# A change to a kernel

A Trainium2 kernel in raw Bass. Each change is traced through the code before it is run; then its result is given, and at the end why.

## The inputs

From the reference program:

~~~python
kernel_name = 'mk_xattn_ffn_d1_seqx_r8_4c5127'
~~~

The reference program's inputs, by name, type and shape:

~~~text
x: float32 [32, 64, 256]
ctx_2048: float32 [32, 64, 256]
L0_xattn_ln_w: float32 [256]
L0_xattn_ln_b: float32 [256]
L0_xattn_wq: float32 [2048, 256]
L0_xattn_wq_scale: float32 []
L0_xattn_q_in_scale: float32 [256]
L0_xattn_wqx: float32 [2048, 256]
L0_xattn_wqx_scale: float32 []
L0_xattn_qx_in_scale: float32 [256]
L0_xattn_wk: float32 [1024, 256]
L0_xattn_wk_scale: float32 []
L0_xattn_k_in_scale: float32 [256]
L0_xattn_wv: float32 [1024, 256]
L0_xattn_wv_scale: float32 []
L0_xattn_v_in_scale: float32 [256]
L0_xattn_w_kv_x: float32 [2048, 256]
L0_xattn_qln_w: float32 [128]
L0_xattn_qln_b: float32 [128]
L0_xattn_kln_w: float32 [128]
L0_xattn_kln_b: float32 [128]
L0_xattn_qxln_w: float32 [128]
L0_xattn_qxln_b: float32 [128]
L0_xattn_kxln_w: float32 [128]
L0_xattn_kxln_b: float32 [128]
L0_xattn_wproj: float32 [256, 4096]
L0_xattn_proj_w_scale: float32 []
L0_xattn_proj_in_scale: float32 []
L0_xattn_proj_smooth: float32 [4096]
L0_ffn_router_w: float32 [256, 8]
L0_ffn_w1: float32 [8, 256, 1024]
L0_ffn_w2: float32 [8, 512, 256]
L0_ffn_w_gate: float32 [256, 1024]
L0_ffn_w_up: float32 [256, 1024]
L0_ffn_w_down: float32 [1024, 256]
~~~

## The kernel

This version passes the check below. Parts that the changes do not touch are left out, as marked.

~~~python
from contextlib import ExitStack
import concourse.bass as bass
from concourse import mybir
F32 = mybir.dt.float32
F16 = mybir.dt.float16
BF16 = mybir.dt.bfloat16
U16 = mybir.dt.uint16
U32 = mybir.dt.uint32
I32 = mybir.dt.int32
ALU = mybir.AluOpType
ACT = mybir.ActivationFunctionType
AX = mybir.AxisListType
RADD = bass.bass_isa.ReduceOp.add
RMAX = bass.bass_isa.ReduceOp.max
P = 128
B, S, H = 32, 64, 256
T = B * S
NT = T // P
KT = H // P
D = 128
NH, G = 16, 8
HPG = NH // G
BANK = 512
HC = BANK // D
NK, NQ, NV = G // HC, NH // HC, G // HC
NN = 3
GU = 4
NG = 2 * (NK + NQ + NV)
KP = 2 * NH
EPS = 1e-5
SCALE = float(D) ** -0.5
FP8_MAX = 448.0
DOWN = 2.0 ** -8
MAGIC = 1.5 * 2.0 ** 30
EXPONENT = 0x7F800000
E, F, SF = 8, 512, 1024
FK = F // P
ET = (2 * T + E * (P - 1)) // P
TURN = 4
CODE = 8
NJ = 3 + 2 * E
PIECE = 1024
NPC = 6 + 3 * E
ROW = 2 * H + 4
XS = 2.0 ** 8
WTOP = 2.0 ** 12
CA = 2.0 ** 5
AC = CA / (WTOP * XS)
YU = 1 / (CA * WTOP)
CTOP = 2.0 ** 13
TINY = 2.0 ** -60
ROOT_UP = 2.0 ** 64
C_LNW, C_LNB, C_INS, C_HLN, C_SMOOTH, C_WS, C_PROJ = 0, 2, 4, 12, 20, 52, 56
NCOL = 58
JQ, JQX, JK, JV = 0, 1, 2, 3
HLN_Q, HLN_QX, HLN_K, HLN_KX = 0, 1, 2, 3
def build(nc, x, ctxT, cols, w_all, wprojT,
# ... lines 58 to 60 left out
    with ExitStack() as top:
        def sb(name, shape, dt, stack=top, side=None):
            return stack.enter_context(nc.sbuf_tensor(name, shape, dt, side=side))
        def bank(name, stack=top):
            return stack.enter_context(nc.psum_tensor(name, [P, BANK], F32))
        def sem(name):
            return top.enter_context(nc.semaphore(name))
# ... lines 68 to 73 left out
        xbuf = nc.dram_tensor("xbuf", [ET * P, ROW // 2], U32, kind="Internal").ap()
# ... lines 75 to 82 left out
        rowbuf = nc.dram_tensor("rowbuf", [P, NT, H], U32, kind="Internal").ap()
# ... lines 84 to 94 left out
        RING = 2
        xq_all = sb("xq", [P, RING, KT, 4, P], F16, attn)
        KB = NG // 2
# ... lines 98 to 107 left out
        names = ("share_set aT_done aTh_done aTl_done wst_in1 wst_in0 cscaled w16_in0 "
# ... lines 109 to 116 left out
                 "wsc_step wsc_done wh_done al_done x2_done us_done sg_done ah_done ys_done "
                 "gu_done ysb_done gT_done y_out gl_done ea_done eh_done eal_done ey_done gh_done esg_done "
                 "eah_done units_done unit_step x_out counts_read ctx_2048 pos_done wjob_done "
                 "wsq_done wtot_done nst_in wst_in2 x ln_step mv_done rstd_done x_in0 x_in1 x_in2 x_in3 n3_pool rw16_done row_out rows_in codes_set xg_in0 xg_in1 xg_in2 xg_in3").split()
        s = {n: sem(n) for n in names}
        def after(eng, name, count):
            if not (isinstance(count, int) and count <= 0):
                eng.wait_ge(s[name], count)
        def flat(ap):
            return ap.rearrange("p a b -> p (a b)")
        def row(ap, i):
            return flat(ap[:, bass.ds(i, 1), :])
        banks = top.enter_context(ExitStack())
        with ExitStack() as ph:
# ... lines 131 to 181 left out
            def rows16(ap):
                return ap.rearrange("p (h i) -> p h i", i=H)
            def ring(t):
                return t % RING
# ... lines 186 to 191 left out
            CTX = ((0, 1), (1, 4), (4, 8), (8, 12), (12, NT))
            def ctx_part(ap, n):
                a, b = CTX[n]
                return ap[:, a:b, :, :].rearrange("p t k c -> p (t k c)")
            def ctx_source(n):
                a, b = CTX[n]
                return cstage[:, a * KT * P:b * KT * P]
            b_w = (b_o[0], b_o[1], b_acc)
            b_sum = b_pt
            ORDER = ((0, 1, 2, 3),) * 4
            PARTS = (JK, JQ, JV, JQX)
            PAIR = ((0, 0), (0, 1), (1, 0), (1, 1), (0, 2), (0, 3), (1, 2), (1, 3))
            SLOTS = PAIR + tuple((t, r) for t in range(2, NT) for r in range(4))
            UNITS = tuple((g, n) for g in (0, 1) for n in range(8)) \
                + tuple((g, n) for group in ((2, 3, 4, 5), (0, 1, 6, 7)) for g in (2, 3) for n in group)
            PREP = 7
            ROWS = -5
            SHARED_SLOT = 57
            def group_of(g, m):
                return 8 * (g // 2) + ((g % 2) if m == 0 else 6 + g % 2 if m == 3 else 1 + 2 * (g % 2) + m)
            def is_wide(g, m):
                return g >= 2 and m in (0, 3)
            def wide_index(g, m):
                return 2 * (g - 2) + m // 3
            def group_rows(g, m):
                return w_all[group_of(g, m), :, :].rearrange("d (h i) -> d h i", i=H)
            def unit_number(g, m, k):
                return UNITS.index((g, 2 * ORDER[g].index(m) + k))
            def place16(g, m):
                if g == 0:
                    return w16[m], "w16_in%d" % m, 16
                if g == 1:
                    return v16[m], "v16_in%d" % m, 16
                n = 2 * (g - 2) + m - 1
                return w16[n], "w16_in%d" % n, 32
            def wide(ap, n):
                return ap.unsqueeze(2).to_broadcast([P, ap.shape[1], n])
            def row_slot(t, part):
                return SLOTS.index((t, 3)) + 2 + part + (1 if t == 0 and part == 2 else 0)
# ... lines 231 to 247 left out
            def store_rows(sp, t):
                sp.wait_ge(s["xn_done"], t + 1)
                sp.dma_start(rowbuf[:, t, :], xr[:, :].bitcast(U32)).then_inc(s["row_out"], 16)
# ... lines 251 to 314 left out
            def pe_scores(pe, N):
                r = SLOTS[N][1]
                pe.wait_ge(s["tev_done"], NN * N + NN)
                after(pe, "sub_done", N)
                for g in range(GU):
                    for b in range(2):
                        last = pe.matmul(b_sc[:, (g * 2 + b) * S:(g * 2 + b + 1) * S], qT[:, r % 2, g * 2 + b, :],
                                         kT[:, r % 2, g, b * S:(b + 1) * S], start=True, stop=True)
                last.then_inc(s["sc_done"], 1)
# ... lines 324 to 370 left out
            def out_sum(t):
                return b_acc[:, H:2 * H] if t == 1 else b_acc[:, 0:H]
# ... lines 373 to 389 left out
            def act_square(c):
                def step(act, N):
                    r = SLOTS[N][1]
                    m = NN * N + c
                    act.wait_ge(s["proj_done"], 4 * N + c + 1)
                    after(act, "ssq_done", m - 1)
                    act.activation(sq[:, m % 2, :], b_pj[c % 2][:, :], ACT.Square).then_inc(s["sq_done"], 1)
                return step
# ... lines 398 to 423 left out
            def act_exp(act, N):
                r = SLOTS[N][1]
                act.wait_ge(s["sub_done"], N + 1)
                act.activation(flat(prob[:, r % 2, :, :]), flat(prob[:, r % 2, :, :]), ACT.Exp, scale=SCALE)\
                    .then_inc(s["exp_done"], 1)
            def act_weight_squares(act, N):
                n = N // 2
                if N % 2 == 0 or n >= NPC:
                    return
                act.wait_ge(s["nst_in"], 16 * n + 16)
                act.activation(nst[:, :], nst[:, :], ACT.Square, accum_out=wsum[:, n:n + 1])\
                    .then_inc(s["wsq_done"], 1)
            def act_rows(act, t, part):
                if part == 1:
                    act.wait_ge(s["n3_pool"], t + 1)
                    after(act, "t3_done", t)
                    after(act, "row_out", 16 * t)
                    act.activation(xr[:, 0:H], n3, ACT.Copy, scale=XS).then_inc(s["xnh_done"], 1)
                if part == 2:
                    act.wait_ge(s["t3_done"], t + 1)
                    act.activation(xhl[:, :, :, bass.ts(t, P)], b_t[:, :, :, :], ACT.Copy).then_inc(s["xh_done"], 1)
            def act_ptev(act, N):
                r = SLOTS[N][1]
                act.wait_ge(s["pt_done"], N + 1)
                after(act, "pv_done", N - 1)
                act.activation(flat(probT[:, r % 2, :, :]), b_pt[:, :], ACT.Copy).then_inc(s["ptev_done"], 1)
            def dve_squares(c):
                def step(dve, N):
                    r = SLOTS[N][1]
                    m = NN * N + c
                    dve.wait_ge(s["sq_done"], m + 1)
                    after(dve, "rs_done", 2 * N - 2)
                    dve.tensor_reduce(ssq[:, r % 2, c, :], sq[:, m % 2, :].rearrange("p (a b) -> p a b", b=D),
                                      axis=AX.X, op=ALU.add).then_inc(s["ssq_done"], 1)
                return step
            def dve_norm(c):
                def step(dve, N):
                    r = SLOTS[N][1]
                    m = NN * N + c
                    dve.wait_ge(s["rs_done"], 2 * N + (1 if c == 0 else 2))
                    dve.wait_ge(s["raw_done"], 4 * N + c + 1)
                    after(dve, "t_done", m - NN + 1)
                    dve.tensor_tensor(nrm[:, c, :].rearrange("p (a b) -> p a b", b=D),
                                      raw[:, r % 2, c, :].rearrange("p (a b) -> p a b", b=D),
                                      wide(rstd[:, r % 2, c, :], D), ALU.mult).then_inc(s["norm_done"], 1)
                return step
            def dve_max(dve, N):
                r = SLOTS[N][1]
                sc = b_sc[:, :].rearrange("p (a b) -> p a b", b=S)
                dve.wait_ge(s["sc_done"], N + 1)
                dve.tensor_reduce(mx[:, r % 2, :], sc, axis=AX.X, op=ALU.max).then_inc(s["mx_done"], 1)
            def dve_sub(dve, N):
                r = SLOTS[N][1]
                sc = b_sc[:, :].rearrange("p (a b) -> p a b", b=S)
                dve.wait_ge(s["mx_done"], N + 1)
                after(dve, "pt_done", N - 1)
                dve.tensor_tensor(prob[:, r % 2, :, :], sc, wide(mx[:, r % 2, :], S), ALU.subtract)\
                    .then_inc(s["sub_done"], 1)
            def dve_sum(dve, N):
                r = SLOTS[N][1]
                dve.wait_ge(s["exp_done"], N + 1)
                dve.tensor_reduce(sm[:, r % 2, :], prob[:, r % 2, :, :], axis=AX.X, op=ALU.add).then_inc(s["sum_done"], 1)
            def dve_recip(dve, N):
                r = SLOTS[N][1]
                dve.wait_ge(s["sum_done"], N + 1)
                dve.reciprocal(rc[:, r % 2, :], sm[:, r % 2, :]).then_inc(s["rc_done"], 1)
            def dve_prob(dve, N):
                r = SLOTS[N][1]
                dve.wait_ge(s["rc_done"], N + 1)
                dve.tensor_tensor(prob[:, r % 2, :, :], prob[:, r % 2, :, :], wide(rc[:, r % 2, :], S), ALU.mult)\
                    .then_inc(s["pn_done"], 1)
# ... lines 495 to 504 left out
            def dve_clip(dve, N):
                r = SLOTS[N][1]
                dve.wait_ge(s["cev_done"], N + 1)
                after(dve, "po_done", N - 1)
                dve.tensor_scalar(flat(catq[:, r % 2, :, :]), flat(cat16[:, :, :]), FP8_MAX * DOWN, -FP8_MAX * DOWN,
                                  ALU.min, ALU.max).then_inc(s["clip_done"], 1)
            def dve_round(dve, N):
                dst = flat(catq[:, SLOTS[N][1] % 2, :, :]).bitcast(U16)
                dve.wait_ge(s["clip_done"], N + 1)
                dve.tensor_scalar(dst, dst, MAGIC, MAGIC, ALU.add, ALU.subtract).then_inc(s["catq_done"], 1)
            def dve_residual(dve, N):
                i, r = SLOTS[N]
                if r != 3:
                    return
                dve.wait_ge(s["po_done"], N + 1)
                xi = flat(x_sb[:, bass.ds(i, 1), :])
                dve.scalar_tensor_tensor(xi, out_sum(i), cout[:, 0:1], xi, ALU.mult, ALU.add)\
                    .then_inc(s["x1_done"], 1)
            def dve_stats(dve, N):
                i, r = SLOTS[N]
                if r == 3:
                    dve.wait_ge(s["x1_done"], i + 1)
                    after(dve, "mv3_done", i)
                    dve.bn_stats(st3[:, :], row(x_sb, i)).then_inc(s["st3_done"], 1)
            def dve_rows(dve, t, part):
                if part == 0:
                    dve.wait_ge(s["st3_done"], t + 1)
                    after(dve, "n3_pool", t)
                    dve.bn_aggr(mv3[:, :], st3[:, :]).then_inc(s["mv3_done"], 1)
                if part == 1:
                    dve.wait_ge(s["xnh_done"], t + 1)
                    dve.scalar_tensor_tensor(xr[:, H:2 * H], n3, XS, xr[:, 0:H], ALU.mult, ALU.subtract)\
                        .then_inc(s["xn_done"], 1)
            def pe_token_T(pe, t, part):
                if part:
                    return
                pe.wait_ge(s["n2_done"], t + 1)
                after(pe, "ptev_done", 4 * t - PREP + 1)
                for k in range(KT):
                    last = pe.transpose(b_pt[:, k * P:(k + 1) * P], n2[:, k * P:(k + 1) * P], ident[:, :])
                last.then_inc(s["tr_done"], 1)
            def act_token(act, t, part):
                if part:
                    return
                act.wait_ge(s["tr_done"], t + 1)
                after(act, "y_done", 4 * t)
                for k in range(KT):
                    act.activation(lnT[:, k, :], b_pt[:, k * P:(k + 1) * P], ACT.Identity,
                                   scale=col[:, C_LNW + k:C_LNW + k + 1], bias=col[:, C_LNB + k:C_LNB + k + 1])\
                        .then_inc(s["lnt_done"], 1)
            def act_token_scaled(act, t, part):
                j = PARTS[part]
                if part == 0:
                    act.wait_ge(s["lnt_done"], KT * t + KT)
                after(act, "q16_done", 4 * t + part - 1)
                for k in range(KT):
                    last = act.activation(y16[:, part % 2, k, :], lnT[:, k, :], ACT.Copy, scale=rin[:, j, k:k + 1])
                last.then_inc(s["y_done"], 1)
# ... lines 563 to 577 left out
            def dve_token_norm(dve, t, part):
                if part:
                    return
                after(dve, "tr_done", t)
                dve.tensor_scalar(n2[:, :], row(x_sb, t), mv[:, bass.ds(t, 1), 0], rstd12[:, bass.ds(t, 1)],
                                  ALU.subtract, ALU.mult).then_inc(s["n2_done"], 1)
            def dve_quantize(dve, t, part):
                M = 4 * t + part
                dst = xq_all[:, ring(t), :, PARTS[part], :]
                dve.wait_ge(s["y_done"], M + 1)
                dve.tensor_scalar(dst, y16[:, part % 2, :, :], FP8_MAX * DOWN, -FP8_MAX * DOWN, ALU.min, ALU.max)\
                    .then_inc(s["q16_done"], 1)
                dve.wait_ge(s["q16_done"], M + 1)
                bits = dst.bitcast(U16)
                dve.tensor_scalar(bits, bits, MAGIC, MAGIC, ALU.add, ALU.subtract).then_inc(s["xq_done"], 1)
# ... lines 593 to 645 left out
                def context_sums():
                    pe.wait_ge(s["csum_done"], 1)
                    pe.matmul(b_sum[:, 4:7], ones[:, :], csum[:, :], start=True, stop=True).then_inc(s["ctot_done"], 1)
                def shared_sums():
                    pe.wait_ge(s["wjob_done"], 1)
                    pe.wait_ge(s["ptev_done"], SHARED_SLOT + 1)
                    pe.matmul(b_sum[:, 0:3], ones[:, :], wjob[:, 0:3], start=True, stop=True).then_inc(s["wtot_done"], 1)
# ... lines 653 to 715 left out
                def router_squares():
                    act.wait_ge(s["rw_in"], 16)
                    act.activation(rwsq[:, :], flat(rw[:, :, :]), ACT.Square, accum_out=sqsum[:, 8:9])\
                        .then_inc(s["wsq4_done"], 1)
                def context_high(n):
                    act.wait_ge(s["wscale_done"], 2)
                    act.activation(ctx_part(ctxh, n), ctx_source(n), ACT.Copy, scale=nsc[:, 1:2]).then_inc(s["ctxh_done"], 1)
# ... lines 723 to 820 left out
                def statistics(c):
                    dve.wait_ge(s[f"x_in{c}"], 16)
                    for t in range(4 * c, 4 * c + 4):
                        after(dve, "mv_done", t - 3)
                        dve.bn_stats(st1[:, t % 4, :], x_sb[:, t, :]).then_inc(s["st_done"], 1)
                    for t in range(4 * c, 4 * c + 4):
                        dve.wait_ge(s["st_done"], t + 1)
                        dve.bn_aggr(mv[:, t, :], st1[:, t % 4, :]).then_inc(s["mv_done"], 1)
                def low(g, *units):
                    for n in units:
                        m, k = ORDER[g][n // 2], n % 2
                        gi, u = group_of(g, m), UNITS.index((g, n))
                        dve.wait_ge(s["whi_done"], u + 1)
                        dve.scalar_tensor_tensor(w_lo[gi // KB][:, k, bass.ts(gi % KB, BANK)], b_w[u % len(b_w)][:, :],
                                                 wscale[:, k, bass.ds(gi, 1)], w_hi[gi // KB][:, k, bass.ts(gi % KB, BANK)],
                                                 ALU.mult, ALU.subtract).then_inc(s["wlo_done"], 1)
                def context_scale():
                    dve.wait_ge(s["wsq4_done"], 9)
                    for n in range(2):
                        dve.tensor_reduce(csum[:, n:n + 1], sqsum[:, 4 - 4 * n:8 - 4 * n], axis=AX.X, op=ALU.add)
                    dve.tensor_copy(csum[:, 2:3], sqsum[:, 8:9]).then_inc(s["csum_done"], 1)
# ... lines 842 to 863 left out
                def router_weights():
                    dve.tensor_scalar(us[:, 4:5], npow[:, 2:3], 1 / (CTOP * XS), None, ALU.mult).then_inc(s["us_done"], 1)
                    dve.tensor_scalar(rw16[:, :, 0:E], rw[:, :, :], nsc[:, 2:3], None, ALU.mult).then_inc(s["ctx_step"], 1)
                    dve.wait_ge(s["ctx_step"], 8)
                    dve.scalar_tensor_tensor(rw16[:, :, E:2 * E], rw[:, :, :], nsc[:, 2:3], rw16[:, :, 0:E],
                                             ALU.mult, ALU.subtract).then_inc(s["rw16_done"], 1)
                def shared_scales():
                    dve.wait_ge(s["wsq_done"], 6)
                    dve.tensor_tensor(wjob[:, 0:2], wsum[:, 0:2], wsum[:, 2:4], ALU.add)
                    dve.tensor_tensor(wjob[:, 2:3], wsum[:, 4:5], wsum[:, 5:6], ALU.add).then_inc(s["wjob_done"], 1)
                def shared_scales_end():
                    dve_scale_chain(dve, 0, slice(0, 3), b_sum[:, 0:3])
                    dve.tensor_scalar(us[:, 0:1], upow[:, 0:1], 1 / (WTOP * XS), None, ALU.mult).then_inc(s["us_done"], 1)
                    dve.tensor_scalar(us[:, 1:2], ainv[:, 0:1], AC, None, ALU.mult).then_inc(s["us_done"], 1)
                    dve.tensor_tensor(us[:, 3:4], upow[:, 0:1], upow[:, 1:2], ALU.mult).then_inc(s["us_done"], 1)
                    dve.wait_ge(s["us_done"], 4)
                    dve.scalar_tensor_tensor(us[:, 2:3], us[:, 3:4], YU, upow[:, 2:3], ALU.mult, ALU.mult)\
                        .then_inc(s["us_done"], 1)
                def context_low(n):
                    dve.wait_ge(s["ctxh_done"], n + 1)
                    dve.scalar_tensor_tensor(ctx_part(ctxl, n), ctx_source(n), nsc[:, 1:2], ctx_part(ctxh, n),
                                             ALU.mult, ALU.subtract).then_inc(s["ctxl_done"], 1)
# ... lines 886 to 943 left out
                    (SHARED_SLOT - 1, "tokens"): shared_scales, (SHARED_SLOT + 1, "token norm"): shared_scales_end,
                    **tail,
                })
            def attention_gpsimd(pool):
                def load16(g, m):
                    w, name, _ = place16(g, m)
                    pool.dma_start(w, group_rows(g, m)).then_inc(s[name], 16)
                def token_rstd(c):
                    at = slice(4 * c, 4 * c + 4)
                    pool.wait_ge(s["mv_done"], 4 * c + 4)
                    pool.tensor_scalar(var12[:, at], mv[:, at, 1], 1.0 + EPS, EPS * EPS, ALU.mult, ALU.add)\
                        .then_inc(s["ln_step"], 1)
                    pool.wait_ge(s["ln_step"], c + 1)
                    pool.tensor_tensor(rstd12[:, at], var12[:, at], neghalf[:, at], ALU.pow).then_inc(s["rstd_done"], 1)
                def output_weights(r):
                    pool.wait_ge(s["ctxl_done"], r + 2)
                    n = GU * HPG
                    pool.dma_start(wproj[:, r * n:(r + 1) * n, :],
                                   wprojT.rearrange("p (k n) -> p k n", n=H)[:, r * n:(r + 1) * n, :])\
                        .then_inc(s[f"wproj_in{r}"], 16)
                pool.memset(ones[:, :], 1.0).then_inc(s["sum_ones"], 1)
                load16(0, 0)
                load16(0, 1)
                pool.memset(cmat[:, :], -1.0 / D)
                pool.memset(ident[:, :], 0.0).then_inc(s["consts"], 1)
                pool.wait_ge(s["consts"], 1)
                pool.affine_select(out=ident[:, :], in_=ident[:, :], compare_op=ALU.not_equal, fill=1.0, base=0,
                                   pattern=[[-1, P]], channel_multiplier=1)
                pool.affine_select(out=cmat[:, :], in_=cmat[:, :], compare_op=ALU.not_equal, fill=1.0 - 1.0 / D, base=0,
                                   pattern=[[-1, P]], channel_multiplier=1).then_inc(s["consts"], 1)
                pool.memset(epsc[:, :], EPS)
                pool.memset(neghalf[:, :], -0.5).then_inc(s["consts"], 1)
                load16(0, 2)
                load16(0, 3)
                pool.wait_ge(s["consts"], 3)
                token_rstd(0)
                for m in range(4):
                    load16(1, m)
                for g in (2, 3):
                    for m in (1, 2):
                        pool.wait_ge(s["wc_done"], unit_number(0, 2 * (g - 2) + m - 1, KT - 1) + 1)
                        load16(g, m)
                pool.memset(zero[:, :], 0.0).then_inc(s["zero_set"], 1)
                pool.wait_ge(s["zero_set"], 1)
                pool.iota(zero[:, 2 * H:2 * H + 2].bitcast(I32), pattern=[[0, 1]], base=T, channel_multiplier=1)\
                    .then_inc(s["zero_set"], 1)
                run_slots(pool, [(3, pool_rstd(0)), (3, pool_rstd(1)), (ROWS, pool_rows)],
                          {1: lambda: (token_rstd(1), output_weights(0)), 2: lambda: output_weights(1), 3: lambda: output_weights(2), 4: lambda: (output_weights(3), token_rstd(2), token_rstd(3))}, {})
        attn.close()
        moe = top.enter_context(ExitStack())
        pos = sb("pos", [P, 2, NT], U32, moe)
        ecode = sb("ecode", [P, -(-ET // CODE)], I32, moe)
        ehot = sb("ehot", [P, ET, E], F32, moe)
        w1h = sb("w1h", [P, E, KT * 2 * F], F16, moe)
        w1l = sb("w1l", [P, E, KT * 2 * F], F16, moe)
        w2h = sb("w2h", [P, E, FK * H], F16, moe)
        w2l = sb("w2l", [P, E, FK * H], F16, moe)
        ug, uu, uy = (sb(n, [P, ET], F32, moe) for n in ("ug", "uu", "uy"))
        x_rows = xbuf.rearrange("(t p) d -> p t d", p=P)
        with ExitStack() as ph:
            NGT = T // BANK
            NF = SF // P
            NS = NGT * NF
            FIRST = 4 * NT - 2
            JOIN = 4 * NT + 4 - FIRST
            AB = 4
            def shared_place(w):
                return w.bitcast(F32).rearrange("p (n t e) -> p n t e", t=NT, e=E)
            place0, place1, place2 = (shared_place(w) for w in (w1l[:, E - 2, :], w2h[:, E - 1, :], w2l[:, E - 1, :]))
            scan = [place0[:, n, :, :] for n in range(5)]
            where, where2, rank = (place0[:, n, :, :] for n in (5, 6, 7))
            where3 = scan[1]
            hot = [place1[:, n, :, :] for n in range(2)]
            picked = [place1[:, n, :, :] for n in (2, 3)]
            logits, both = place2[:, 0, :, :], place2[:, 1, :, :]
            before = w2l[:, E - 1, :].bitcast(F32)[:, 2 * P:3 * P]
            assert NT * E == P
            top8, idx8 = (w2h[:, E - 2, n * 2 * P:(n + 1) * 2 * P].bitcast(dt).rearrange("p (t e) -> p t e", e=E)
                          for n, dt in ((0, F32), (1, U32)))
            idxf = sb("idxf", [P, NT, 2], F32, ph)
            score = sb("score", [P, 2, NT], F32, ph)
            iota_i = sb("iota_i", [P, ET], I32, ph)
            iota_f = sb("iota_f", [P, ET], F32, ph)
            nti = sb("nti", [P, E], I32, ph)
            ntj = sb("ntj", [P, E], I32, ph)
            escan = [sb(f"escan{n}", [P, E], F32, ph) for n in range(4)]
            base = sb("base", [P, E], F32, ph)
            base2 = sb("base2", [P, E], F32, ph)
            posf = sb("posf", [P, 2, NT], F32, ph)
            eidx = sb("eidx", [P, ET], F32, ph)
            eidx7 = sb("eidx7", [P, ecode.shape[1] * CODE], F32, ph)
            codef = [sb(f"codef{n}", [P, ecode.shape[1]], F32, ph) for n in range(CODE)]
            gap = sb("gap", [P, NT], F32, ph)
            egap = sb("egap", [P, NT], F32, ph)
            den = sb("den", [P, NT], F32, ph)
            sw = [[sb(f"{n}{part}", [P, KT * SF], F16, ph, "right") for part in ("h", "l")] for n in ("gate", "up", "down")]
            stage = [sb(f"wload{n}", [P, PIECE], F32, ph, "right") for n in range(2)] + [nst]
            sg = [sb(f"sg{n}", [P, BANK], F32, ph, "right") for n in range(2)]
            a32 = [sb(f"a32{n}", [P, BANK], F32, ph, "right") for n in range(2)]
            ah = [sb(f"ah{n}", [P, BANK], F16, ph, "right") for n in range(AB)]
            al = [sb(f"al{n}", [P, BANK], F16, ph, "right") for n in range(AB)]
            xn = sb("xn", [P, NT, ROW], F16, ph, "right")
            own = xn[:, :, 2 * H:2 * H + 2].bitcast(I32)
            share = xn[:, :, 2 * H + 2:ROW].bitcast(F32)
            tmp, tmp2 = (w[:, E - 1, 0:2 * ET * E].bitcast(F32).rearrange("p (t e) -> p t e", e=E) for w in (w1h, w1l))
            up1, up1i, up2, uy0 = (w1h[:, E - 2, 2 * n * ET:2 * (n + 1) * ET].bitcast(F32) for n in range(4))
            b_g, b_u, b_y = (b_pj[0], b_tr), (b_pj[1], b_sc), b_o
            gh = [sb(f"gh{n}", [P, KT * P], F16, ph) for n in range(2)]
            gl = [sb(f"gl{n}", [P, KT * P], F16, ph) for n in range(2)]
            uys = sb("uys", [P, ET], F32, ph)
            aTh, aTl = ah[2:4], al[2:4]
            b_a = b_pt[:, :].bitcast(F16).rearrange("p (m c) -> p m c", m=2)
            b_x = b_acc[:, :].bitcast(F16)[:, 0:2 * H]
            b_ey = b_o[0][:, 0:H]
            b_rank, b_tot = (b_acc[:, n * P:(n + 1) * P] for n in range(2))
            b_wt = b_acc[:, 0:NJ - 3]
            block = ph.enter_context(nc.Block())
            PIECE_SLOTS = (6, 7, 9, 10) + tuple(range(12, 19)) + (19, 19) + tuple(range(20, 25)) + (25, 25) + tuple(range(26, 30))
            assert len(PIECE_SLOTS) == NPC - 6
            def pieces_at(n):
                return [6 + k for k in range(NPC - 6) if PIECE_SLOTS[k] == n]
            def xrow(t):
                return xn[:, t % NT, :]
            def run_slots3(eng, steps, behind):
                for N in range(JOIN, NS + 2):
                    for ahead, step, label in steps:
                        if 0 <= N + ahead < NS:
                            step(eng, (N + ahead) // NF, (N + ahead) % NF)
                        behind.get((N, label), lambda: None)()
            def piece(n):
                at = stage[n % 3][:, :], s[f"wst_in{n % 3}"], 16 * (n // 3) + 16
                if n < 4:
                    j, half = n % 2, slice(n // 2 * SF // 2, (n // 2 + 1) * SF // 2)
                    src, *came = at
                    return (src.rearrange("p (k f) -> p k f", k=KT), *came), j, \
                        *(w[:, :].rearrange("p (k f) -> p k f", k=KT)[:, :, half] for w in sw[j])
                if n < 6:
                    cols = slice((n - 4) * PIECE, (n - 3) * PIECE)
                    return at, 2, sw[2][0][:, cols], sw[2][1][:, cols]
                e, m = (n - 6) // 3, (n - 6) % 3
                if m < 2:
                    cols = slice(m * PIECE, (m + 1) * PIECE)
                    return at, 3 + 2 * e, w1h[:, e, cols], w1l[:, e, cols]
                return at, 4 + 2 * e, w2h[:, e, :], w2l[:, e, :]
            def act_piece(act, n):
                (src, came, count), j, high, low = piece(n)
                act.wait_ge(came, count)
                act.activation(high, src, ACT.Copy, scale=wsc[:, j:j + 1]).then_inc(s["wh_done"], 1)
            def dve_piece(dve, n):
                (src, came, count), j, high, low = piece(n)
                dve.wait_ge(s["wh_done"], n + 1)
                dve.scalar_tensor_tensor(low, src, wsc[:, j:j + 1], high, ALU.mult, ALU.subtract)\
                    .then_inc(s["wl_done"], 1)
            OUT_PIECES = (11, 18, 27)
            def store_group(sp, g):
                sp.wait_ge(s["x2_done"], 2 * g + 2)
                sp.dma_start(out_t[:, 4 * g:4 * g + 4, :], x_sb[:, 4 * g:4 * g + 4, :]).then_inc(s["x_out"], 16)
            @block.sync
            def _(sp):
                attention_sync(sp)
                sp.wait_ge(s["proj_done"], 4 * (4 * NT - 2))
                for n in range(NPC):
                    if n == 2:
                        sp.wait_ge(s["wsq_done"], NPC)
                    after(sp, "wl_done", n - 2)
                    sp.dma_start(stage[n % 3][:, :], ffw[n, :, :]).then_inc(s[f"wst_in{n % 3}"], 16)
                    if n == 4:
                        store_rows(sp, NT - 2)
                    if n == 6:
                        store_rows(sp, NT - 1)
                        sp.wait_ge(s["row_out"], 16 * NT)
                        sp.wait_ge(s["proj_done"], 16 * NT)
                        sp.dma_start(xn[:, :, 0:2 * H].bitcast(U32), rowbuf).then_inc(s["rows_in"], 16)
                    if n in OUT_PIECES:
                        store_group(sp, OUT_PIECES.index(n))
                sp.wait_ge(s["scattered"], 16 * 2 * NT)
                for q in range(-(-ET // TURN)):
                    if q == NT // TURN:
                        store_group(sp, NGT - 1)
                    if q >= NT // TURN:
                        sp.wait_ge(s["y_out"], 16 * (TURN * q - NT + TURN))
                    a, b = TURN * q, min(TURN * q + TURN, ET)
                    sp.dma_start(xn[:, a % NT:a % NT + b - a, :].bitcast(U32), x_rows[:, a:b, :]).then_inc(s[f"xg_in{q % 4}"], 16)
            @block.gpsimd
            def _(pool):
                attention_gpsimd(pool)
                pool.wait_ge(s["x1_done"], NT)
                pool.wait_ge(s["xn_done"], NT)
                pool.iota(own, pattern=[[P, NT], [0, 1]], base=0, channel_multiplier=1)
                pool.iota(iota_i[:, :], pattern=[[1, ET]], base=0, channel_multiplier=0).then_inc(s["iota_done"], 1)
                pool.affine_select(out=before, in_=ones[:, :], compare_op=ALU.is_gt, fill=0.0, base=0,
                                   pattern=[[1, P]], channel_multiplier=-1).then_inc(s["before_set"], 1)
                pool.wait_ge(s["before_set"], 1)
                pool.wait_ge(s["rows_in"], 16)
                pool.wait_ge(s["pos_done"], 1)
                for slot in range(2):
                    after(pool, "scattered", 16 * NT * slot)
                    pool.tensor_copy(share, score[:, slot, :].unsqueeze(2)).then_inc(s["share_set"], 1)
                    pool.wait_ge(s["share_set"], slot + 1)
                    for t in range(NT):
                        pool.wait_ge(s["gu_done"], (NT * slot + t) // 3 + 16)
                        pool.indirect_dma_start(xbuf[:, :],
                                                bass.IndirectOffsetOnAxis(ap=pos[:, slot, t:t + 1], axis=0),
                                                xn[:, t, :].bitcast(U32), None).then_inc(s["scattered"], 16)
                pool.wait_ge(s["scattered"], 16 * 2 * NT)
                pool.wait_ge(s["x_out"], 16 * NGT)
                for t in range(ET):
                    pool.wait_ge(s["ysb_done"], t + 1)
                    after(pool, "y_out", 16 * t)
                    pool.indirect_dma_start(out[:, :], bass.IndirectOffsetOnAxis(ap=xrow(t)[:, 2 * H:2 * H + 2].bitcast(I32), axis=0),
                                            xrow(t)[:, 0:2 * H].bitcast(F32), None, compute_op=ALU.add).then_inc(s["y_out"], 16)
                pool.wait_ge(s["y_out"], 16 * ET)
            @block.tensor
            def _(pe):
                def gather_T(t):
                    if t % TURN == 0:
                        pe.wait_ge(s[f"xg_in{t // TURN % 4}"], 16 * (t // NT + 1))
                    after(pe, "gl_done", t)
                    for k in range(2 * KT):
                        last = pe.transpose(b_x[:, k * P:(k + 1) * P], xrow(t)[:, k * P:(k + 1) * P], ident16[:, :])
                    last.then_inc(s["gT_done"], 1)
                def first(t, e):
                    n = t % 2
                    pe.wait_ge(s["gl_done"], t + 1)
                    if t < 2:
                        pe.wait_ge(s["a_done"], NS - 1 + t)
                    after(pe, "ea_done", t - 1)
                    for k in range(KT):
                        for m, (xx, w) in enumerate(((gh, w1h), (gh, w1l), (gl, w1h))):
                            for c, o in enumerate((b_g[n], b_u[n])):
                                at = k * 2 * F + c * F
                                last = pe.matmul(o[:, :], xx[n][:, k * P:(k + 1) * P],
                                                 w[:, bass.ds(e, 1), at:at + F].rearrange("p a b -> p (a b)"),
                                                 start=(k == 0 and m == 0), stop=(k == KT - 1 and m == 2))
                    last.then_inc(s["eh_done"], 1)
                def product_T(t):
                    n = t % 2
                    pe.wait_ge(s["eal_done"], t + 1)
                    after(pe, "aTl_done", t)
                    for m, a in enumerate((ah, al)):
                        for c in range(FK):
                            last = pe.transpose(b_a[:, m, c * P:(c + 1) * P], a[n][:, c * P:(c + 1) * P], ident16[:, :])
                    last.then_inc(s["aT_done"], 1)
                def second(t, e):
                    n = t % 2
                    pe.wait_ge(s["aTl_done"], t + 1)
                    if t == 0:
                        pe.wait_ge(s["x2_done"], 2 * NGT)
                    after(pe, "ysb_done", t)
                    for c in range(FK):
                        for m, (a, w) in enumerate(((aTh, w2h), (aTh, w2l), (aTl, w2h))):
                            last = pe.matmul(b_ey, a[n][:, c * P:(c + 1) * P],
                                             w[:, bass.ds(e, 1), c * H:(c + 1) * H].rearrange("p a b -> p (a b)"),
                                             start=(c == 0 and m == 0), stop=(c == FK - 1 and m == 2))
                    last.then_inc(s["ey_done"], 1)
                codes = []
                def load_codes():
                    pe.wait_ge(s["codes_set"], 1)
                    held = [pe.alloc_register(f"code{n}") for n in range(ecode.shape[1])]
                    pe.reg_load(held, ecode[0:1, :])
                    codes.extend(bass.RuntimeValue.of_register_unchecked(reg, min_val=0, max_val=E ** CODE - 1) for reg in held)
                def expert(t):
                    reg = pe.alloc_register(f"expert{t}")
                    pe.reg_mov(reg, codes[t // CODE] // E ** (t % CODE) % E)
                    return bass.RuntimeValue.of_register_unchecked(reg, min_val=0, max_val=E - 1)
                def gather(t):
                    return lambda: gather_T(t)
                es = []
                def begin():
                    es.extend((expert(0), expert(1), expert(2)))
                    gather_T(1)
                    first(0, es[0])
                def begin_end():
                    gather_T(2)
                    first(1, es[1])
                    product_T(0)
                def ranks():
                    pe.wait_ge(s["both_done"], 1)
                    pe.wait_ge(s["before_set"], 1)
                    pe.matmul(b_rank, before, both.rearrange("p a b -> p (a b)"), start=True, stop=True)
                    pe.matmul(b_tot, ones[:, :], both.rearrange("p a b -> p (a b)"), start=True, stop=True)\
                        .then_inc(s["rank_done"], 1)
                def up_part(c, g, f):
                    n = NF * g + f
                    w, b = ((sw[0], b_g), (sw[1], b_u))[c]
                    for k in range(KT):
                        for m, (part, xx) in enumerate(((0, xh), (0, xl), (1, xh))):
                            last = pe.matmul(b[f % 2][:, :], w[part][:, k * SF + f * P:k * SF + (f + 1) * P],
                                             xx[:, k, g * BANK:(g + 1) * BANK],
                                             start=(k == 0 and m == 0), stop=(k == KT - 1 and m == 2))
                    if c:
                        last.then_inc(s["gu_done"], 1)
                def up(pe, g, f):
                    n = NF * g + f
                    if f == 0:
                        pe.wait_ge(s["xh_done"], 4 * g + 4)
                    after(pe, "a_done", n - 1)
                    up_part(0, g, f)
                    up_part(1, g, f)
                def first_gate(n):
                    def run():
                        if n == 0:
                            pe.wait_ge(s["xh_done"], 4)
                            pe.wait_ge(s["raw_done"], 16 * NT)
                        if n == 1:
                            pe.wait_ge(s["tev_done"], NN * 4 * NT)
                        pe.wait_ge(s["wl_done"], 2 if n < 4 else 4)
                        after(pe, "a_done", n - 1)
                        up_part(0, 0, n)
                    return run
                def first_up(n):
                    def run():
                        if n == 1:
                            pe.wait_ge(s["sub_done"], 4 * NT)
                        up_part(1, 0, n)
                    return run
                def down(pe, g, f):
                    n = NF * g + f
                    pe.wait_ge(s["al_done"], n + 1)
                    if n == 0:
                        pe.wait_ge(s["wl_done"], 5)
                        pe.wait_ge(s["cev_done"], 4 * NT)
                    if n == 4:
                        pe.wait_ge(s["wl_done"], 6)
                    if f == 0:
                        after(pe, "x2_done", 2 * g)
                    for t in range(4):
                        for m, (a, part) in enumerate(((ah, 0), (ah, 1), (al, 0))):
                            last = pe.matmul(b_y[t // 2][:, t % 2 * H:(t % 2 + 1) * H], a[f % AB][:, t * P:(t + 1) * P],
                                             sw[2][part][:, f * H:(f + 1) * H],
                                             start=(f == 0 and m == 0 and t % 2 == 0), stop=(f == NF - 1 and m == 2),
                                             skip_group_check=True)
                    last.then_inc(s["ys_done"], 1)
                def downs(*steps):
                    def run():
                        for n in steps:
                            down(pe, 0, n)
                    return run
                def expert_sums():
                    pe.wait_ge(s["wjob_done"], 2)
                    pe.wait_ge(s["x1_done"], NT)
                    pe.matmul(b_wt, ones[:, :], wjob[:, 3:NJ], start=True, stop=True).then_inc(s["wtot_done"], 1)
                def last_routes():
                    pe_route(pe, NT - 2)
                    pe_route(pe, NT - 1)
                tail = {}
                for n in range(JOIN + 1):
                    tail[FIRST - 1 + n, "project 0"] = first_gate(n)
                    tail[FIRST - 1 + n, "project 1"] = first_up(n)
                tail[FIRST + 3, "project 3"] = downs(0)
                tail[FIRST + 4, "first transposes"] = expert_sums
                tail[FIRST + 4, "project 3"] = downs(1, 2)
                tail[FIRST + 5, "project 3"] = downs(3, 4)
                attention_tensor(pe, tail)
                run_slots3(pe, [(1, up, "up"), (-1, down, "down")], {
                    (6, "up"): last_routes, (10, "up"): ranks, (20, "up"): load_codes,
                    (31, "up"): gather(0), (31, "down"): begin, (32, "down"): begin_end,
                })
                for t in range(ET):
                    if t + 2 < ET:
                        first(t + 2, es[t + 2])
                    if t + 3 < ET:
                        gather_T(t + 3)
                        es.append(expert(t + 3))
                    second(t, es[t])
                    if t + 1 < ET:
                        product_T(t + 1)
            @block.scalar
            def _(act):
                def high_x(t):
                    n = t % 2
                    act.wait_ge(s["gT_done"], t + 1)
                    after(act, "eh_done", t - 1)
                    act.activation(gh[n][:, :], b_x[:, 0:H], ACT.Copy).then_inc(s["gh_done"], 1)
                def gate_x(t):
                    n = t % 2
                    act.wait_ge(s["eh_done"], t + 1)
                    act.activation(sg[n][:, :], b_g[n][:, :], ACT.Silu, scale=ug[:, t:t + 1])\
                        .then_inc(s["esg_done"], 1)
                def split(t):
                    n = t % 2
                    act.wait_ge(s["ea_done"], t + 1)
                    after(act, "aT_done", t - 1)
                    act.activation(ah[n][:, :], a32[n][:, :], ACT.Copy).then_inc(s["eah_done"], 1)
                def high_T(t):
                    n = t % 2
                    act.wait_ge(s["aT_done"], t + 1)
                    after(act, "ey_done", t - 1)
                    act.activation(aTh[n][:, :], b_a[:, 0, :], ACT.Copy).then_inc(s["aTh_done"], 1)
                def output(t):
                    act.wait_ge(s["ey_done"], t + 1)
                    act.activation(xrow(t)[:, 0:2 * H].bitcast(F32), b_ey, ACT.Copy, scale=uys[:, t:t + 1])\
                        .then_inc(s["ysb_done"], 1)
                def begin():
                    act.wait_ge(s["units_done"], 1)
                    high_x(1)
                    gate_x(0)
                    split(0)
                    high_x(2)
                    gate_x(1)
                    split(1)
                    high_T(0)
                def gap_exp():
                    act.wait_ge(s["gap_done"], 1)
                    act.activation(egap[:, :], gap[:, :], ACT.Exp, scale=us[:, 4:5]).then_inc(s["egap_done"], 1)
                def gate(act, g, f):
                    n = NF * g + f
                    act.wait_ge(s["gu_done"], n + 1)
                    after(act, "a_done", n - 1)
                    act.activation(sg[f % 2][:, :], b_g[f % 2][:, :], ACT.Silu, scale=us[:, 0:1]).then_inc(s["sg_done"], 1)
                def weights(act, g, f):
                    for n in pieces_at(NF * g + f):
                        act_piece(act, n)
                def high(act, g, f):
                    n = NF * g + f
                    act.wait_ge(s["a_done"], n + 1)
                    after(act, "ys_done", n - AB + 1)
                    act.activation(ah[f % AB][:, :], a32[f % 2][:, :], ACT.Copy).then_inc(s["ah_done"], 1)
                def units_known():
                    act.wait_ge(s["us_done"], 5)
                def shared(n):
                    def run():
                        if n == 0:
                            act.wait_ge(s["wsc_done"], 1)
                        act_piece(act, n)
                    return run
# ... lines 1370 to 1393 left out
                def link(ins):
                    steps[0] += 1
                    ins.then_inc(s["route_step"], 1)
                    dve.wait_ge(s["route_step"], steps[0])
                def expert_scales():
                    dve.wait_ge(s["wsq_done"], NPC)
                    dve.tensor_tensor(wjob[:, 3:NJ:2], wsum[:, 6:NPC:3], wsum[:, 7:NPC:3], ALU.add)
                    dve.tensor_copy(wjob[:, 4:NJ:2], wsum[:, 8:NPC:3]).then_inc(s["wjob_done"], 1)
                def expert_scales_end():
                    dve_scale_chain(dve, 1, slice(3, NJ), b_wt)
                def shared(n):
                    return lambda: dve_piece(dve, n)
# ... lines 1406 to 1415 left out
                def indices():
                    for t in range(NT):
                        last = dve.max_index(idx8[:, t, :], top8[:, t, :], logits[:, t, :])
                    link(last)
# ... lines 1420 to 1429 left out
                def scores():
                    dve.wait_ge(s["egap_done"], 1)
                    link(dve.tensor_scalar(den[:, :], egap[:, :], 1.0, None, ALU.add))
                    link(dve.reciprocal(score[:, 0, :], den[:, :]))
                    dve.tensor_tensor(score[:, 1, :], score[:, 0, :], egap[:, :], ALU.mult)
                def counts():
                    dve.wait_ge(s["rank_done"], 1)
                    dve.tensor_copy(scan[0], b_tot.rearrange("p (a b) -> p a b", b=E))
                    link(dve.tensor_copy(rank, b_rank.rearrange("p (a b) -> p a b", b=E)))
                def tile_scans():
                    for n, d in enumerate((1, 2, 4, 8)):
                        a, b = scan[n], scan[n + 1]
                        dve.tensor_copy(b[:, 0:d, :], a[:, 0:d, :])
                        link(dve.tensor_tensor(b[:, d:NT, :], a[:, d:NT, :], a[:, 0:NT - d, :], ALU.add))
# ... lines 1444 to 1464 left out
                def tiles():
                    past = ehot
                    link(dve.tensor_tensor(past[:, :, :], iota_f[:, :].unsqueeze(2).to_broadcast([P, ET, E]),
                                           escan[3][:, :].unsqueeze(1).to_broadcast([P, ET, E]), ALU.is_ge))
                    link(dve.tensor_reduce(eidx[:, :], past[:, :, :], axis=AX.X, op=ALU.add))
                    dve.memset(eidx7[:, ET:ecode.shape[1] * CODE], 0.0)
                    link(dve.tensor_scalar(eidx7[:, 0:ET], eidx[:, :], float(E - 1), None, ALU.min))
                def codes():
                    def digit(n):
                        return eidx7[:, n:ecode.shape[1] * CODE:CODE]
# ... lines 1475 to 1481 left out
                def expert_units():
                    for n, tm in ((3, tmp), (4, tmp2)):
                        pw = upow[:, n:3 + 2 * E:2].unsqueeze(1).to_broadcast([P, ET, E])
                        dve.tensor_tensor(tm, ehot[:, :, :], pw, ALU.mult).then_inc(s["unit_step"], 1)
                    dve.wait_ge(s["unit_step"], 2)
                    dve.tensor_reduce(up1, tmp, axis=AX.X, op=ALU.add).then_inc(s["unit_step"], 1)
                    dve.tensor_reduce(up2, tmp2, axis=AX.X, op=ALU.add).then_inc(s["unit_step"], 1)
# ... lines 1489 to 1497 left out
                def low(dve, g, f):
                    n = NF * g + f
                    dve.wait_ge(s["ah_done"], n + 1)
                    dve.scalar_tensor_tensor(al[f % AB][:, :], a32[f % 2][:, :], 1.0, ah[f % AB][:, :],
                                             ALU.mult, ALU.subtract).then_inc(s["al_done"], 1)
                def product(dve, g, f):
                    n = NF * g + f
                    dve.wait_ge(s["sg_done"], n + 1)
                    after(dve, "al_done", n - 1)
                    dve.scalar_tensor_tensor(a32[f % 2][:, :], b_u[f % 2][:, :], us[:, 1:2], sg[f % 2][:, :],
                                             ALU.mult, ALU.mult).then_inc(s["a_done"], 1)
                def weights_low(dve, g, f):
                    for n in pieces_at(NF * g + f):
                        dve_piece(dve, n)
                def low_x(t):
                    n = t % 2
                    dve.wait_ge(s["gh_done"], t + 1)
                    dve.tensor_copy(gl[n][:, :], b_x[:, H:2 * H]).then_inc(s["gl_done"], 1)
                    dve.tensor_tensor(uys[:, t:t + 1], uy[:, t:t + 1],
                                      xrow(t)[:, 2 * H + 2:ROW].bitcast(F32), ALU.mult)
                def product_x(t):
                    n = t % 2
                    dve.wait_ge(s["esg_done"], t + 1)
                    after(dve, "eal_done", t - 1)
                    dve.scalar_tensor_tensor(a32[n][:, :], b_u[n][:, :], uu[:, t:t + 1], sg[n][:, :],
                                             ALU.mult, ALU.mult).then_inc(s["ea_done"], 1)
                def split(t):
                    n = t % 2
                    dve.wait_ge(s["eah_done"], t + 1)
                    dve.scalar_tensor_tensor(al[n][:, :], a32[n][:, :], 1.0, ah[n][:, :], ALU.mult, ALU.subtract)\
                        .then_inc(s["eal_done"], 1)
                def low_T(t):
                    n = t % 2
                    dve.wait_ge(s["aTh_done"], t + 1)
                    dve.tensor_copy(aTl[n][:, :], b_a[:, 1, :]).then_inc(s["aTl_done"], 1)
                def first_low():
                    dve.wait_ge(s["units_done"], 1)
                    low_x(0)
                def begin():
                    low_x(1)
                    product_x(0)
                def begin_end():
                    split(0)
                    low_x(2)
                    product_x(1)
                    split(1)
                    low_T(0)
                def outputs(dve, g, f):
                    if f == NF - 1:
                        dve.wait_ge(s["ys_done"], NF * g + NF)
                        for t in range(2):
                            xi = x_sb[:, 4 * g + 2 * t:4 * g + 2 * t + 2, :].rearrange("p a d -> p (a d)")
                            dve.scalar_tensor_tensor(xi, b_y[t][:, :], us[:, 2:3], xi, ALU.mult, ALU.add)\
                                .then_inc(s["x2_done"], 1)
                def counts_and_scans():
                    counts()
                    tile_scans()
# ... lines 1555 to 1582 left out
def kernel(**inputs):
# ... lines 1584 to 1586 left out
    def tr(a):
        return np.ascontiguousarray(np.asarray(a).T)
    def columns(name):
        return np.asarray(inputs[name]).reshape(-1, P).T
    def scalar(name):
        return np.broadcast_to(np.asarray(inputs[name]).reshape(1, 1), (P, 1))
# ... lines 1593 to 1611 left out
    def pieces(w):
        return w.reshape(-1, PIECE // w.shape[1], P, w.shape[1]).transpose(0, 2, 1, 3).reshape(-1, P, PIECE)
    def halves(w):
        return w.reshape(KT, P, 2, SF // 2).transpose(2, 1, 0, 3).reshape(2, P, PIECE)
# ... lines 1616 to 1620 left out
    args = [nc.dram_tensor(f"in_{n}", v.shape, mybir.dt.from_np(v.dtype), kind="ExternalInput").ap()
            for n, v in arrays.items()]
    out = nc.dram_tensor("out_0", (T + P, H), F32, kind="ExternalOutput").ap()
# ... lines 1624 to 1627 left out
~~~

## The check

Each version is built for the chip and then run in the instruction-level simulator with its race detector on. The run must end, and the outputs must be finite and agree with the reference within bounds. A version can fail by a data race, a semaphore race, a deadlock, NaN or inf, wrong values, a read of memory that it has not written, or a refusal by the build. The simulator fills memory that was never written with NaN and refuses most reads of bytes that still belong to an earlier tile. The race detector takes semaphore waits and drains, with what follows from them, as order. Queue order serves between TensorE's matmuls and transposes, except in the row-tile case below; on another engine it does not order a compute instruction's write after an earlier compute instruction's read, whatever the distance. It also counts as data races, when nothing orders them, two engines on one PSUM bank and 32-partition quadrant, reads included; two matmuls from different row tiles of one tiling mode into one bank and quadrant; and two Pool instructions in which different Q7 cores both read or both write the same 16 partitions, the cores being counted from each operand's start partition. A wait on an engine's compute instruction covers its earlier compute instructions. Most reads of SBUF or PSUM bytes last written under another tensor's name are refused, padding included.

## Change 1, to the kernel above

~~~diff
--- before.py
+++ after.py
@@ -1149,7 +1149,7 @@
                 pool.wait_ge(s["x_out"], 16 * NGT)
                 for t in range(ET):
                     pool.wait_ge(s["ysb_done"], t + 1)
-                    after(pool, "y_out", 16 * t)
+                    pass
                     pool.indirect_dma_start(out[:, :], bass.IndirectOffsetOnAxis(ap=xrow(t)[:, 2 * H:2 * H + 2].bitcast(I32), axis=0),
                                             xrow(t)[:, 0:2 * H].bitcast(F32), None, compute_op=ALU.add).then_inc(s["y_out"], 16)
                 pool.wait_ge(s["y_out"], 16 * ET)
~~~

### Trace

1. The diff has one hunk, in the Pool stream's final loop `for t in range(ET)`. It replaces `after(pool, "y_out", 16 * t)` with `pass`. The touched items are semaphore `y_out`, the DRAM tensor `out` (destination of the accumulate), and the rows `xrow(t)` of `xn` (source and indices). No shape, tile or bank changes.

2. Sizes. T = 32·64 = 2048, NT = 16, and ET = (4096 + 8·127)//128 = 5112//128 = 39. The loop therefore issues 39 indirect DMAs, each `compute_op=ALU.add` into `out[:, :]`, each adding 16 to `y_out`.

3. What the removed wait held. For t = 0, `after` with count 0 emitted nothing. For t = 1 it waited for `y_out` >= 16, so DMA 0 had landed before DMA 1 was issued; for t = 20, 320; for t = 38, 608. All accumulates were thus serialized. What remains per trip is `pool.wait_ge(s["ysb_done"], t + 1)`, and after the loop `y_out` >= 624.

4. Do two accumulates touch the same bytes? Each token goes to two experts: `pos[:, slot, t:t + 1]` for slots 0 and 1 scatters each token row into two rows of `xbuf`, carrying the token number from `own`. The two rows belong to different experts, hence different tiles of 128 rows. The destination index is read at run time from `xrow(t)[:, 2 * H:2 * H + 2]`. So for each of the 2048 tokens two of the 39 DMAs read and write one `out` row. Padding rows take T + partition from the iota with `base=T`, so several partly filled tiles also share rows 2048 to 2175.

5. Does anything else order DMA t and DMA t+1? `ysb_done` is raised by Activation's `output(t)`, whose printed waits are `ey_done`, not `y_out`. `ey_done` t+1 comes from `second(t)`, which waits on `aTl_done` and `ysb_done` >= t. None of these derives from DMA t-1's completion.

6. The sync queue does wait on `y_out`: for q >= NT // TURN = 4, `sp.wait_ge(s["y_out"], 16 * (TURN * q - NT + TURN))`. At q = 4 it is 16·4 = 64, at q = 5 128, at q = 9 16·24 = 384. It gates reload of `xn` slots, and through `xg_in`, `gather_T`, `gT_done`, and the chain to `ysb_done`, it holds DMA t behind earlier ones. Tile 16 (q = 4) needs `y_out` >= 64, so DMA 16 comes after DMAs 0 to 3 under the old serial count. Nothing puts DMA 1 behind DMA 0, or DMA 15 behind any earlier one. Tiles 0 to 15 have no reload wait on `y_out` at all.

7. Does the shared queue order them? All come from gpsimd on one queue. The Trainium skill's DMA page says two DMAs through one engine are not ordered, and that an accumulate reads its destination and writes later, with a write landing between being lost; the completion semaphore is the ordering available. Queue order does not close this.

8. Could the static extent matter? The detector may see the whole `out[:, :]` or the actual rows. On either reading DMAs overlap: whole-tensor makes DMA 0 and 1 conflict at once; actual rows make the conflict depend on a token chosen by two experts whose tiles lie among unordered DMAs, or on padding rows. A token's tiles under experts 0 and 1 lie near one another, roughly within the first dozen tiles, where no `y_out` wait exists. So a pair exists on ordinary routing.

9. A second consequence: `y_out` at 64 for q = 4 used to mean that DMAs 0 to 3 had all landed. With several in flight, the count of 64 can be filled from engine increments of DMAs 0 to 4 and later. The wait is then satisfiable by different increments, a semaphore race, and the refill of `xn` slots 0 to 3 can meet a source read still running. The same skill page warns of two in-flight DMAs sharing one semaphore. Whether this is reported depends on how completion is modelled; its first meeting is at q = 4's wait, on the sync queue, and that wait stands in the stream already while DMA 0 to 3 are issued.

10. Which is met first? DMA 1 is issued after `ysb_done` reaches 2, roughly one tile of work after DMA 0. The accumulate overlap on `out` arises there, the second DMA. The count ambiguity also starts with DMA 1's increment unordered after DMA 0's, but a waiter needs the 64 count, later. The final wait of 624 needs all increments and is unambiguous.

11. Weighing: no deadlock follows, since a wait was only removed; no operand or space changes. The accumulates to `out` are unordered, which a race detector should flag as a DRAM data race ahead of any value check. The semaphore ambiguity at 64 is the rival. The forecast is a data race, with the semaphore race second.

Verdict before the run: it fails with a data race (chance of passing: 5 in 100).

### Result

The version failed with a semaphore race.

~~~text
SemaphoreRace: Pool (I-1738) increments semaphore 214:y_out from 64 to 80 and is not ordered after SP (I-247)'s wait for it >= 64, which can be met by Pool (I-1722) (incremented it to 16), Pool (I-1726) (incremented it to 32), Pool (I-1730) (incremented it to 48), Pool (I-1734) (incremented it to 64) and also by Pool (I-1726) (incremented it to 32), Pool (I-1730) (incremented it to 48), Pool (I-1734) (incremented it to 64) and this update: on hardware the wait may pass after either.
~~~

## Why change 1 failed

Another version passed the same check. Against the failing version:

~~~diff
--- before.py
+++ after.py
@@ -1141,17 +1141,20 @@
                     pool.tensor_copy(share, score[:, slot, :].unsqueeze(2)).then_inc(s["share_set"], 1)
                     pool.wait_ge(s["share_set"], slot + 1)
                     for t in range(NT):
-                        pool.wait_ge(s["gu_done"], (NT * slot + t) // 3 + 16)
+                        pool.wait_ge(s["gu_done"], (NT * slot + t) // 2 + 14)
                         pool.indirect_dma_start(xbuf[:, :],
                                                 bass.IndirectOffsetOnAxis(ap=pos[:, slot, t:t + 1], axis=0),
                                                 xn[:, t, :].bitcast(U32), None).then_inc(s["scattered"], 16)
                 pool.wait_ge(s["scattered"], 16 * 2 * NT)
+                pool.drain()
                 pool.wait_ge(s["x_out"], 16 * NGT)
                 for t in range(ET):
                     pool.wait_ge(s["ysb_done"], t + 1)
-                    pass
+                    after(pool, "y_out", 16 * t)
                     pool.indirect_dma_start(out[:, :], bass.IndirectOffsetOnAxis(ap=xrow(t)[:, 2 * H:2 * H + 2].bitcast(I32), axis=0),
                                             xrow(t)[:, 0:2 * H].bitcast(F32), None, compute_op=ALU.add).then_inc(s["y_out"], 16)
+                    if t < NT:
+                        pool.drain()
                 pool.wait_ge(s["y_out"], 16 * ET)
             @block.tensor
             def _(pe):
~~~

The removed `after(pool, "y_out", 16 * t)` kept one accumulate in flight. The sync queue's first refill wait is at q = 4: `16 * (TURN * q - NT + TURN)` = 64, meaning the DMAs for t = 0 to 3 have landed. The message's increments to 16, 32, 48 and 64 are those four, and I-1738 is t = 4. That DMA waits only for `ysb_done` >= 5, and nothing on its path needs the refill. Its 16 can therefore replace those of t = 0, so 64 no longer proves that DMA 0 landed. The message states the rule: a wait that different increments can meet.

The restored `after` orders the t = 4 increment behind a count of 64, so only the first four can meet it. This is a cure. The changed `gu_done` threshold is not what the message calls for; whether it or the added drains matter alone is not run.

A chip could be harmed too (not run). The Trainium skill's DMA page says that two DMAs in flight sharing a semaphore can pass a wait early, and that another accumulate's write landing between read and write is lost. The refill of `xn` slots 0 to 3 could overwrite rows DMA 0 is still reading, and tokens routed to two experts could lose an addend.

The trace in hindsight. Step 10 went wrong. It placed the first fault at the second DMA: "The accumulate overlap on `out` arises there". Step 4 had already said that a token's two rows belong to different experts. With 4096 rows over 8 experts, an expert averages 512 rows, or four tiles, and `first(t, es[t])` uses one expert per tile. Tiles 0 and 1 are thus likely one expert's and name different tokens, so DMA 1 need not meet DMA 0 in any row. Step 8 left open a whole-tensor reading, under which DMAs 0 and 1 would conflict at once; the message reports no conflict at DMA 1. Step 11 carried the wrong ranking into the forecast. Why later accumulates drew no data race before this, the message does not say.

Step 9 had the real mechanism, with the right count of 64 and "DMAs 0 to 4". Step 10 then put it later, though the extra increment that breaks the count comes as early as t = 4. The counts in steps 2, 3 and 6 are right. Step 6 is false, though, in saying that nothing puts DMA 15 behind any earlier one. The tensor queue runs `gather_T(t + 3)` before `second(t)`, so `second(13)` stands behind `gather_T(16)` and its wait for the q = 4 refill. DMAs 13 to 15 are therefore issued only after the sync queue's wait for 64, just as step 6 says of DMA 16. This does not reach DMA 4. The other fault named, unordered accumulates, is absent from the passing version, because the wait is back.

To carry over. When a wait that serializes DMAs on one semaphore is removed, find every other waiter on that semaphore and check whether a later DMA's 16 can stand in for an earlier one's. Before ranking an overlap of indirect DMAs ahead of that, work out which rows the first few actually name.
